# A change to a kernel

A Trainium2 kernel in raw Bass. Each change is traced through the code before it is run; then its result is given, and at the end why.

## The inputs

From the reference program:

~~~python
kernel_name = 'mk_xattn_seq_d1_seqx_r2_9a43aa'
~~~

The reference program's inputs, by name, type and shape:

~~~text
x: float32 [8, 512, 1024]
ctx_2048: float32 [8, 512, 1024]
mask_Bx1xSxS2_ff0: float32 [8, 1, 512, 512]
L0_xattn_Wq: float32 [1024, 1024]
L0_xattn_bq: float32 [1024]
L0_xattn_Wk: float32 [1024, 256]
L0_xattn_bk: float32 [256]
L0_xattn_Wv: float32 [1024, 256]
L0_xattn_bv: float32 [256]
L0_xattn_Wo: float32 [1024, 1024]
L0_xattn_bo: float32 [1024]
L0_xattn_gamma: float32 [1024]
L0_xattn_beta: float32 [1024]
~~~

## The kernel

This version passes the check below. Parts that the changes do not touch are left out, as marked.

~~~python
from contextlib import ExitStack
import concourse.bass as bass
from concourse import mybir
F32 = mybir.dt.float32
F32R = mybir.dt.float32r
ALU = mybir.AluOpType
# ... lines 7 to 28 stand in the diff
        put(-0.5, "load_stack")
# ... lines 30 to 39 stand in the diff
        for j in range(2):
            put(1.3 + j, "v_turn", j)
            put(2.2 + j, "v_out", j)
        for st in (2, 3):
            put(6.6 + 2 * (st - 2), "mask_turn", st)
            put(7.6 + 2 * (st - 2), "mask_out", st)
    if g == 7 and more:
        put(-0.7, "load_mask")
        for st in (0, 1):
            put(14.6 + 4 * st, "mask_turn", st)
# ... lines 50 to 57 stand in the diff
            x = first + gap * d
# ... lines 59 to 76 stand in the diff
    if last and g == 5:
        put(3.5, "recip", 0)
    return [e for _, _, e in sorted(at, key=lambda x: (x[0], x[1]))]
def prologue():
    at = []
    for src in range(2):
        at += [("x_load", src, 0), ("x_load", src, 1)]
        for d in range(8):
            at.append(("x_turn", src, d))
            if d + 2 < 8:
                at.append(("x_load", src, d + 2))
            at += [("x_hi", src, d), ("x_lo", src, d)]
        if src == 0:
# ... lines 90 to 99 stand in the diff
                at += [("mask_turn", m - 5), ("mask_out", m - 5)]
            if m >= 7:
                at += [("p1", i) for i in range(4 * (m - 7), min(4 * (m - 6), 16))]
            if m == 10:
                at += [("shift_neg",), ("shift_turn",), ("shift_out",)]
    return at
def attention_kernel(nc, x, ctx, mask, wq, bq, wk, bk, wv, bv, wo, bo, gamma, beta, out):
    B, L, D = x.shape
    S = ctx.shape[1]
    KV = wk.shape[1]
    HD = 32
    NG = KV // HD
    GH = D // KV
    KD = D // P
    LT, ST = L // P, S // P
    SCALE = float(HD) ** -0.5
    EPS = 1e-6
    NB = B
    assert (L, S, GH * HD, NG, KD) == (512, 512, P, 8, 8)
    STEPS = [timeline(g, True, False) for g in range(NG)]
    LAST = [timeline(g, False, True) for g in range(NG)]
    FIRST = prologue()
# ... lines 122 to 133 left out
        for g, step in enumerate(steps):
# ... lines 135 to 146 left out
    def use0(t, key):
        return FIRST0.index(key) + 1 if isinstance(t, int) and t < 0 else 20 * (t + 1) + BODY0.index(key) + 1
# ... lines 149 to 153 left out
    with ExitStack() as stack:
        def sb(name, shape, dt, where=stack):
            return where.enter_context(nc.sbuf_tensor(name, shape, dt))
        def sem(name):
            return stack.enter_context(nc.semaphore(name))
        def dram(name, shape, dt):
            return nc.dram_tensor(name, shape, dt, kind="Internal").ap()
        q_hi_d = dram("q_hi_d", [NB * NG, P, L], F32)
        q_lo_d = dram("q_lo_d", [NB * NG, P, L], F32)
        k_hi_d = dram("k_hi_d", [NB * 2, P, S], F32)
        k_lo_d = dram("k_lo_d", [NB * 2, P, S], F32)
        o_d = dram("o_d", [NB * NG, P, L], F32)
        r_d = dram("r_d", [NB * NG, GH, L], F32)
        ri_d = dram("ri_d", [NB * NG, GH, L], F32)
        w_hi = sb("w_hi", [P, KD, D + 2 * KV], F32R)
        w_lo = sb("w_lo", [P, KD, D + 2 * KV], F32R)
        xT_hi = sb("xT_hi", [P, KD, L], F32R)
        xT_lo = sb("xT_lo", [P, KD, L], F32R)
        x_raw = sb("x_raw", [P, 2, L], F32)
        ident = sb("ident", [P, P], F32)
        ones = sb("ones", [P, HD], F32)
        bq_c = sb("bq_c", [P, NG], F32)
        bq_s = sb("bq_s", [P, NG], F32)
        bkv_c = sb("bkv_c", [P, 4], F32)
        eps_c = sb("eps_c", [P, 1], F32)
# ... lines 179 to 185 stand in the diff
                return sb(name, shape, dt, first_part)
            mask_l = sb1("mask_l", [P, LT, S], F32)
            mask_s = sb1("mask_s", [P, ST, L], F32)
            probs = sb1("probs", [P, 8, L], F32)
# ... lines 190 to 200 stand in the diff
        y_sb = sb("y_sb", [P, 2, D], F32)
        z_sb = sb("z_sb", [P, 2, D], F32)
        bo_b = sb("bo_b", [P, D], F32)
        gamma_b = sb("gamma_b", [P, D], F32)
        beta_b = sb("beta_b", [P, D], F32)
        stats = sb("stats", [P, 2, 6], F32)
        mean_var = sb("mean_var", [P, 2], F32)
        std = sb("std", [P, 1], F32)
        rstd = sb("rstd", [P, 1], F32)
        bank = [stack.enter_context(nc.psum_tensor(f"bank{i}", [P, 512], F32)) for i in range(8)]
        S1, S2, O_ps, R_ps, C = bank[0:2], bank[2:4], bank[4], bank[5], bank[6:8]
        Y = bank[0:4]
        consts_ready = sem("consts_ready")
        biases_in = sem("biases_in")
        bias_scaled = sem("bias_scaled")
        w_in = [sem(f"w_in{i}") for i in range(8)]
        w_hi_done, w_lo_done = sem("w_hi_done"), sem("w_lo_done")
# ... lines 218 to 225 stand in the diff
        p1_done, max_done = sem("p1_done"), sem("max_done")
        neg_hi, neg_lo = sem("neg_hi"), sem("neg_lo")
# ... lines 228 to 234 stand in the diff
        rows_in = sem("rows_in")
        o_in = [sem(f"o_in{i}") for i in range(4)]
        normed, on_hi, on_lo = sem("normed"), sem("on_hi"), sem("on_lo")
        res_in = [sem("res_in0"), sem("res_in1")]
        res_bo = sem("res_bo")
        y_full, y_added = sem("y_full"), sem("y_added")
# ... lines 241 to 257 stand in the diff
            for g in range(NG):
                for e in STEPS[g]:
                    do(0, g, e)
            with eng.Fori(1, NB - 1) as t:
                for g in range(NG):
                    for e in STEPS[g]:
                        do(t, g, e)
            for g in range(NG):
                for e in LAST[g]:
# ... lines 267 to 272 stand in the diff
            if d >= 2:
                return use_c(t, d % 2, ("x_turn", src, d - 2))
            if src == 1:
                return use_c(t, d % 2, ("x_turn", 0, d + 6))
            if isinstance(t, int) and t < 0:
                return 0
            return use_c(t - 1, d % 2, ("x_turn", 1, d + 6))
        def mask_use(t, st):
            if st < 2:
                return use1(t - 1, ("mask_turn", st))
            return use1(t, ("mask_turn", st))
        def w_place(n):
            return (n // 2, (n % 2) * 512) if n < 16 else (n - 16, D)
        def rows_of(a, part):
            cut = NG * (NB - 1)
            r = (a[0:cut] if part == 0 else a[cut:NG * NB]).rearrange("g h l -> (g h l)")
# ... lines 289 to 295 left out
        def _(sp):
# ... lines 297 to 302 left out
            for k, n in enumerate(order):
                if k >= 8:
                    sp.wait_ge(w_lo_done, k - 7)
                for cols, src in w_piece(n):
                    sp.dma_start(probs[:, k % 8, cols], src).then_inc(w_in[k % 8], 16)
                if k == 0:
                    with nc.allow_non_contiguous_dma(reason="bias columns, once"):
                        sp.dma_start(bq_c[:, :], bq.rearrange("(g p) -> p g", p=P)).then_inc(biases_in, 16)
                        sp.dma_start(bkv_c[:, 0:2], bk.rearrange("(g p) -> p g", p=P)).then_inc(biases_in, 16)
                        sp.dma_start(bkv_c[:, 2:4], bv.rearrange("(g p) -> p g", p=P)).then_inc(biases_in, 16)
            def do(t, g, e):
                kind = e[0]
                if kind == "x_load":
                    src, d = e[1], e[2]
                    before = use_of_turn(t, src, d)
                    wait(sp, c_full[d % 2], before)
                    dram_in = (ctx, x)[src][t + 1].rearrange("(a p) d -> p a d", p=P)[:, :, d * P:(d + 1) * P]
                    sp.dma_start(x_raw[:, d % 2, :].rearrange("p (a d) -> p a d", a=LT), dram_in)\
                      .then_inc(x_in[d % 2], 16)
                elif kind == "load_mask":
# ... lines 323 to 341 stand in the diff
                    k_hi, k_lo = (a[kr][k0:k0 + HD, :] for a in (k_hi_d, k_lo_d))
                    for i, (q, k) in enumerate(((q_hi, k_hi), (q_lo, k_hi), (q_hi, k_lo))):
                        sp.dma_start(k_stack[b][HD * i:HD * (i + 1), :].bitcast(F32), k).then_inc(stack_in, 16)
                        sp.dma_start(q_stack[b][HD * i:HD * (i + 1), :, :].bitcast(F32), q).then_inc(stack_in, 16)
                elif kind == "shift_out":
                    G = group(t, g) + 1
                    b = (g + 1) % 2
                    wait(sp, c_free[1], use1(t, ("shift_turn", g)))
# ... lines 350 to 357 stand in the diff
                        sp.wait_ge(wo_lo_done, n - 1)
# ... lines 359 to 375 stand in the diff
            sp.dma_start(beta_b[:, :], beta.rearrange("(a d) -> a d", a=1).broadcast_to([P, D])).then_inc(rows_in, 16)
            def load_o(b, g):
                n = NG * b + g
                wait(sp, on_lo, n - 3)
                sp.dma_start(o_raw[:, g % 4, :], o_d[n]).then_inc(o_in[g % 4], 16)
                for h in range(GH):
                    sp.dma_start(r_inv[HD * h:HD * (h + 1), g % 4, :],
                                 ri_d[n][h:h + 1, :].broadcast_to([HD, L])).then_inc(o_in[g % 4], 16)
            def load_res(b, lt):
                T = LT * b + lt
                wait(sp, y_added, 2 * (T - 1))
                sp.dma_start(x_res[:, lt % 2, :], x[b, lt * P:(lt + 1) * P, :]).then_inc(res_in[lt % 2], 16)
            def store(b, lt):
                T = LT * b + lt
                sp.wait_ge(z_done, T + 1)
                sp.dma_start(out[b, lt * P:(lt + 1) * P, :], z_sb[:, lt % 2, :]).then_inc(z_stored[lt % 2], 16)
            sp.wait_ge(ri_stored, 16)
            for g in range(NG):
                load_o(0, g)
                if g == 3:
                    load_res(0, 0)
                    load_res(0, 1)
# ... lines 398 to 417 stand in the diff
        def _(pool):
            nc.gpsimd.memset(ident[:, :], 0.0).then_inc(consts_ready, 1)
            nc.gpsimd.memset(ones[:, :], 1.0).then_inc(consts_ready, 1)
            nc.gpsimd.memset(eps_c[:, :], EPS).then_inc(consts_ready, 1)
            for i in range(2):
                pool.wait_ge(consts_ready, 3 + i)
                nc.gpsimd.memset(k_stack[i][96:98, :].bitcast(F32), 1.0).then_inc(consts_ready, 1)
# ... lines 425 to 430 stand in the diff
                nc.gpsimd.tensor_tensor(w_lo[:, k, c:c + 512], x_raw[:, n % 2, :],
                                        w_hi[:, k, c:c + 512].bitcast(F32), ALU.subtract).then_inc(wo_lo_done, 1)
            def lo(b, g, odd):
                n = NG * b + g
                _, d_lo = halves(odd)
                d_hi, _ = halves(odd)
                pool.wait_ge(on_hi, n + 1)
                nc.gpsimd.tensor_tensor(d_lo[:, g, :], o_raw[:, g % 4, :], d_hi[:, g, :].bitcast(F32),
                                        ALU.subtract).then_inc(on_lo, 1)
            def residual(b, lt):
                T = LT * b + lt
                pool.wait_ge(res_in[lt % 2], 16 * (2 * b + lt // 2 + 1))
                nc.gpsimd.tensor_tensor(x_res[:, lt % 2, :], x_res[:, lt % 2, :], bo_b[:, :], ALU.add)\
                  .then_inc(res_bo, 1)
# ... lines 445 to 447 left out
            def batch_rows(b, odd, more):
                for lt in range(LT):
                    residual(b, lt)
                    if more:
                        lo(b + 1, 2 * lt, 1 - odd)
                        lo(b + 1, 2 * lt + 1, 1 - odd)
            with pool.Fori(0, NB // 2 - 1) as p:
                batch_rows(2 * p, 0, True)
                batch_rows(2 * p + 1, 1, True)
            batch_rows(NB - 2, 0, True)
            batch_rows(NB - 1, 1, False)
        @block.scalar
        def _(act):
            order = list(range(16, 24)) + list(range(16))
            count = [0] * 8
            for k, n in enumerate(order):
                count[k % 8] += 32 if n >= 16 else 16
                act.wait_ge(w_in[k % 8], count[k % 8])
                d, c = w_place(n)
                nc.scalar.activation(w_hi[:, d, c:c + 512], probs[:, k % 8, :], ACT.Copy).then_inc(w_hi_done, 1)
            act.wait_ge(biases_in, 48)
            nc.scalar.mul(bq_s[:, :], bq_c[:, :], SCALE).then_inc(bias_scaled, 1)
            act.wait_ge(bias_scaled, 1)
            def do(t, g, e):
                kind = e[0]
# ... lines 473 to 497 stand in the diff
                    wait(act, pv_done, 4 * NG * t)
                    nc.scalar.activation(v_sb[:, :, j * P:(j + 1) * P],
                                         C[1][:, :].rearrange("p (s d) -> p s d", s=ST), ACT.Copy)\
                      .then_inc(c_free[1], 1)
                elif kind == "mask_out":
                    st = e[1]
                    act.wait_ge(c_full[1], use1(t, ("mask_turn", st)))
                    nt = t + 1 if g == 7 else t
                    wait(act, masked, 128 * nt - 16 + 4 * st + 4 if not (isinstance(nt, int) and nt == 0) else 0)
                    nc.scalar.activation(mask_s[:, st, :], C[1][:, :], ACT.Copy).then_inc(c_free[1], 1)
                elif kind == "shift_out":
                    G = group(t, g) + 1
                    act.wait_ge(c_full[1], use1(t, ("shift_turn", g)))
                    wait(act, shift_in, 32 * G)
                    nc.scalar.activation(shift_rows[:, :], C[1][0:32, 0:P], ACT.Copy).then_inc(c_free[1], 1)
                elif kind == "p2":
                    i = e[1]
# ... lines 515 to 536 stand in the diff
                act.wait_ge(normed, n + 1)
                wait(act, y_full, 8 * (b - 1) if not (isinstance(b, int) and b == 0) else 0)
                nc.scalar.activation(d_hi[:, g, :], o_raw[:, g % 4, :], ACT.Copy).then_inc(on_hi, 1)
            def root(b, lt):
                T = LT * b + lt
                act.wait_ge(y_mv, T + 1)
                nc.scalar.activation(std[:, :], mean_var[:, 1:2], ACT.Sqrt, bias=eps_c[:, :]).then_inc(y_std, 1)
            for g in range(NG):
                hi(0, g, 0)
            def batch_rows(b, odd, more):
                for lt in range(LT):
                    if more:
                        hi(b + 1, 2 * lt, 1 - odd)
                        hi(b + 1, 2 * lt + 1, 1 - odd)
                    root(b, lt)
            batch_rows(0, 0, True)
            batch_rows(1, 1, True)
            with act.Fori(1, NB // 2 - 1) as p:
                batch_rows(2 * p, 0, True)
                batch_rows(2 * p + 1, 1, True)
            batch_rows(NB - 2, 0, True)
            batch_rows(NB - 1, 1, False)
        @block.vector
        def _(dve):
            order = list(range(16, 24)) + list(range(16))
            for k, n in enumerate(order):
                dve.wait_ge(w_hi_done, k + 1)
                d, c = w_place(n)
                nc.vector.tensor_tensor(w_lo[:, d, c:c + 512], probs[:, k % 8, :],
                                        w_hi[:, d, c:c + 512].bitcast(F32), ALU.subtract).then_inc(w_lo_done, 1)
            def do(t, g, e):
# ... lines 568 to 589 stand in the diff
                                                   scale=1.0, scalar=LOWEST, op0=ALU.add, op1=ALU.max,
                                                   accum_out=row_max[:, i:i + 1]).then_inc(max_done, 1)
                elif kind == "shift_neg":
                    G = group(t, g) + 1
                    dve.wait_ge(max_done, 16 * (G + 1))
                    if not (isinstance(t, int) and t < 0):
                        pt, pg = (t, g - 1) if g > 0 else (t - 1, NG - 1)
                        dve.wait_ge(c_full[1], use1(pt, ("shift_turn", pg)))
                    nc.vector.tensor_scalar(shift[:, 0:16], row_max[:, :], -1.0, None, ALU.mult).then_inc(neg_hi, 1)
                    dve.wait_ge(neg_hi, G + 1)
                    nc.vector.scalar_tensor_tensor(out=shift[:, 16:32], in0=row_max[:, :], scalar=-1.0,
                                                   in1=shift[:, 0:16].bitcast(F32), op0=ALU.mult, op1=ALU.subtract)\
                      .then_inc(neg_lo, 1)
                elif kind == "p2":
                    i = e[1]
                    st = i // 4
                    n = 16 * group(t, g) + i
                    if g == 0 and i % 4 == 0:
                        dve.wait_ge(c_free[1], mask_use(t, st))
                    dve.wait_ge(p2_done, n + 1)
                    nc.vector.tensor_tensor(S2[i % 2][:, :], S2[i % 2][:, :], mask_s[:, st, :], ALU.add)\
                      .then_inc(masked, 1)
                elif kind == "recip":
                    dve.wait_ge(r_in, 16)
                    nc.vector.reciprocal(sums[:, 0:EARLY], sums[:, 0:EARLY]).then_inc(r_done, 1)
            walk(dve, do)
            dve.wait_ge(r_in, 32)
            nc.vector.reciprocal(sums[:, EARLY:], sums[:, EARLY:]).then_inc(r_done, 1)
# ... lines 618 to 624 left out
            def rows(b, lt):
# ... lines 626 to 628 left out
                for c in range(2):
                    dve.wait_ge(y_full, 2 * T + c + 1)
                    nc.vector.tensor_tensor(y_sb[:, i, c * 512:(c + 1) * 512], Y[2 * i + c][:, :],
                                            x_res[:, i, c * 512:(c + 1) * 512], ALU.add).then_inc(y_added, 1)
# ... lines 633 to 635 left out
                dve.wait_ge(wo_hi_done, 16)
# ... lines 637 to 639 left out
                wait(dve, z_stored[i], 16 * (2 * b + lt // 2))
                nc.vector.scalar_tensor_tensor(out=z_sb[:, i, :], in0=y_sb[:, i, :], scalar=mean_var[:, 0:1],
                                               in1=gamma_b[:, :], op0=ALU.subtract, op1=ALU.mult).then_inc(y_cen, 1)
# ... lines 643 to 646 left out
                nc.vector.scalar_tensor_tensor(out=z_sb[:, i, :], in0=z_sb[:, i, :], scalar=rstd[:, :],
                                               in1=beta_b[:, :], op0=ALU.mult, op1=ALU.add).then_inc(z_done, 1)
            def batch_rows(b, more):
                for lt in range(LT):
                    if more:
                        norm(b + 1, 2 * lt)
                        norm(b + 1, 2 * lt + 1)
                    rows(b, lt)
# ... lines 655 to 659 left out
        def _(pe):
            pe.wait_ge(consts_ready, 6)
            def do(t, g, e):
                kind = e[0]
                if kind == "x_turn":
                    src, d = e[1], e[2]
                    c = d % 2
                    n = use_c(t, c, ("x_turn", src, d))
                    pe.wait_ge(x_in[c], 16 * (8 * (t + 1) + 4 * src + d // 2 + 1))
                    wait(pe, c_free[c], n - 1)
                    for a in range(LT):
                        mm = nc.tensor.transpose(C[c][:, a * P:(a + 1) * P], x_raw[:, c, a * P:(a + 1) * P],
                                                 ident[:, :])
                    mm.then_inc(c_full[c], 1)
                elif kind == "mm":
                    m, a, b = e[1], e[2], e[3]
                    col = D + m * P if m < 4 else (m - 4) * P
                    if a == 0:
# ... lines 678 to 681 left out
                        wait(pe, c_free[0], use0(t, ("mm", m)) - 1)
                        if m in (0, 4):
                            for c in range(2):
                                pe.wait_ge(c_free[c], use_c(t, c, ("x_turn", m // 4, 6 + c)))
                    for n in range(a, b):
                        d, part = n // 3, n % 3
                        w = (w_lo, w_hi, w_hi)[part]
                        xx = (xT_hi, xT_lo, xT_hi)[part]
                        mm = nc.tensor.matmul(C[0][:, :], w[:, d, col:col + P], xx[:, d, :],
                                              start=(n == 0), stop=(n == 23))
                    if b == 24:
                        mm.then_inc(c_full[0], 1)
                elif kind == "v_turn":
                    j = e[1]
                    n = use1(t, e)
                    wait(pe, c_free[1], n - 1)
                    if j == 0:
                        pe.wait_ge(c_free[0], use0(t - 1, ("mm", 3)))
                    for s in range(ST):
                        mm = nc.tensor.transpose(C[1][:, s * P:(s + 1) * P], vT_sb[:, j, s * P:(s + 1) * P],
                                                 ident[:, :])
                    mm.then_inc(c_full[1], 1)
                elif kind == "mask_turn":
                    st = e[1]
                    n = use1(t, e)
                    wait(pe, c_free[1], n - 1)
                    if st == 0:
                        pe.wait_ge(mask_in, 16 * (t + 2))
                    for a in range(LT):
                        mm = nc.tensor.transpose(C[1][:, a * P:(a + 1) * P], mask_l[:, a, st * P:(st + 1) * P],
                                                 ident[:, :])
                    mm.then_inc(c_full[1], 1)
                elif kind == "shift_turn":
                    G = group(t, g) + 1
                    wait(pe, c_free[1], use1(t, ("shift_turn", g)) - 1)
                    pe.wait_ge(neg_lo, G + 1)
                    nc.tensor.transpose(C[1][0:32, 0:P], shift[:, :].bitcast(F32), ident[:, :])\
                      .then_inc(c_full[1], 1)
                elif kind == "p1":
                    i = e[1]
                    G = group(t, g) + 1
                    b = (g + 1) % 2
                    h, lt = i // 4, i % 4
                    if i == 0:
                        pe.wait_ge(stack_in, 96 * (G + 1))
                    wait(pe, max_done, 16 * G + i - 1)
                    nc.tensor.matmul(S1[i % 2][:, :], q_stack[b][0:96, h, lt * P:(lt + 1) * P], k_stack[b][0:96, :],
                                     start=True, stop=True).then_inc(p1_done, 1)
                elif kind == "p2":
                    i = e[1]
                    G = group(t, g)
                    b = g % 2
                    st, h = i // 4, i % 4
                    if i == 0:
                        pe.wait_ge(shift_in, 32 * (G + 1))
                    wait(pe, exp_done, 16 * G + i - 1)
                    nc.tensor.matmul(S2[i % 2][:, :], k_stack[b][0:98, st * P:(st + 1) * P], q_stack[b][0:98, h, :],
# ... lines 739 to 761 stand in the diff
                pe.wait_ge(on_lo, NG * (b + 1))
                for lt in range(LT):
                    T = LT * b + lt
                    i = lt % 2
                    for c in range(2):
                        if isinstance(b, int) and b == 0 and lt < 2:
                            pe.wait_ge(exp_done, 16 * NG * NB)
                            pe.wait_ge(max_done, 16 * NG * NB)
                        else:
                            pe.wait_ge(y_added, 2 * (T - 2) + c + 1)
                        for k in range(KD):
                            for n, (o, w) in enumerate(((d_hi, w_lo), (d_lo, w_hi), (d_hi, w_hi))):
                                mm = nc.tensor.matmul(Y[2 * i + c][:, :], o[:, k, lt * P:(lt + 1) * P],
                                                      w[:, k, c * 512:(c + 1) * 512],
                                                      start=(k == 0 and n == 0), stop=(k == KD - 1 and n == 2))
                        mm.then_inc(y_full, 1)
# ... lines 778 to 784 left out
def kernel(**inputs):
# ... lines 786 to 791 left out
    for name in _INS:
        a = _np.ascontiguousarray(inputs[name])
        arrays[f"in_{name}_dram"] = a
        args.append(nc.dram_tensor(f"in_{name}_dram", a.shape, _mybir.dt.from_np(a.dtype), kind="ExternalInput").ap())
    shape = inputs["x"].shape
    args.append(nc.dram_tensor("out_0_dram", shape, _mybir.dt.float32, kind="ExternalOutput").ap())
# ... lines 798 to 800 left out
~~~

## The check

Each version is built for the chip and then run in the instruction-level simulator with its race detector on. The run must end, and the outputs must be finite and agree with the reference within bounds. A version can fail by a data race, a semaphore race, a deadlock, NaN or inf, wrong values, a read of memory that it has not written, or a refusal by the build. The simulator fills memory that was never written with NaN and refuses most reads of bytes that still belong to an earlier tile.

## Change 1, to the kernel above

~~~diff
--- before.py
+++ after.py
@@ -7,22 +7,17 @@
 ACT = mybir.ActivationFunctionType
 P = 128
 LOWEST = -3.4028234e38
+HEAD, TAIL = 5, 7
 def timeline(g, project, last):
     at = []
     def put(pos, *entry):
         at.append((pos, len(at), entry))
     more = not (last and g == 7)
-    p2_at, p1_at = [], []
-    pos = 0
-    for _ in range(6):
-        p2_at.append(pos)
-        pos += 1
-    for n in range(21):
-        (p2_at if n % 4 == 3 else p1_at).append(pos)
-        pos += 1
-    for _ in range(5):
-        p2_at.append(pos)
-        pos += 1
+    mixed = 32 - HEAD - TAIL
+    inner = 16 - HEAD - TAIL
+    p2_at = list(range(HEAD)) + [HEAD + (mixed * (n + 1)) // (inner + 1) - 1 for n in range(inner)] + \
+        list(range(32 - TAIL, 32))
+    p1_at = [pos for pos in range(32) if pos not in p2_at]
     for i, x in enumerate(p2_at):
         put(x, "p2", i)
     if more:
@@ -30,10 +25,12 @@
         for i, x in enumerate(p1_at):
             put(x, "p1", i)
         put(p1_at[-1] + 0.4, "shift_neg")
-        put(29.5, "shift_turn")
-        put(30.5, "shift_out")
+        put(p2_at[-TAIL] + 0.6, "shift_turn")
+        put(p2_at[-TAIL + 1] + 0.6, "shift_out")
     put(p2_at[1] + 0.1, "pv_before")
-    put(p2_at[3] + 0.1, "out_group")
+    put(p2_at[2] + 0.1, "out_before")
+    put(p2_at[3] + 0.1, "sums_before")
+    put(p2_at[7] + 0.1, "sums_out_before")
     for st in range(3):
         put(p2_at[4 * st + 5] + 0.1, "pv", st)
     if g == 0:
@@ -50,8 +47,8 @@
             put(16.6 + 4 * st, "mask_out", st)
     if project and g in (0, 3):
         src = g // 3
-        first = 11.0 if g == 0 else 1.0
-        gap = (31.0 - first - 3) / 8
+        first = 11.0 if g == 0 else 3.0
+        gap = (31.0 - first - 1) / 8
         for d in range(2):
             put(-0.4, "x_load", src, d)
         for d in range(8):
@@ -59,18 +56,24 @@
             put(x, "x_turn", src, d)
             if d + 2 < 8:
                 put(x + 0.01, "x_load", src, d + 2)
-            put(x + 1.2, "x_hi", src, d)
-            put(x + 1.9, "x_lo", src, d)
+            put(x + 1.0, "x_hi", src, d)
+            put(x + 1.5, "x_lo", src, d)
     if project and g in (1, 2, 4, 5, 6, 7):
-        j0 = 2 * (g - 1) if g < 3 else 4 + 2 * (g - 4)
-        for a in range(2):
-            m = j0 + a
-            for n in range(12):
-                put(16 * a + n + 0.5, "mm", m, 2 * n, 2 * n + 2)
-            kind = "v_keep" if m in (2, 3) else "split"
-            put(16 * a + 12.7, kind, m)
-            if kind == "split":
-                put(16 * a + 14.2, "split_lo", m)
+        m = 2 * (g - 1) if g < 3 else 4 + 2 * (g - 4)
+        where = [-0.2] * 6
+        for pos in range(32):
+            alone = pos < HEAD or pos >= 32 - TAIL
+            where += [pos + 0.5] * (2 if alone else 1)
+        where = where[:24] + where[-24:]
+        for n in range(0, 48, 2):
+            put(where[n], "mm", m + n // 24, n % 24, n % 24 + 2)
+        put(where[23] + 0.7, "keep", m, 0)
+        put(where[23] + 1.4, "split", m, 0)
+    if g in (2, 3, 5, 6, 7, 0) and (project or g == 0):
+        m = {2: 1, 3: 3, 5: 5, 6: 7, 7: 9, 0: 11}[g]
+        back = 1 if g == 0 else 0
+        put(0.6, "keep", m, back)
+        put(1.2, "split", m, back)
     if last and g in (1, 2, 3, 4):
         for n in range(4):
             put(4.5 + 7 * n, "wo_hi_lo", 4 * (g - 1) + n)
@@ -90,10 +93,7 @@
             at.append(("load_mask",))
         for m in (range(4) if src == 0 else range(4, 12)):
             at.append(("mm", m, 0, 24))
-            if m in (2, 3):
-                at.append(("v_keep", m))
-            else:
-                at += [("split", m), ("split_lo", m)]
+            at += [("keep", m, 0), ("split", m, 0)]
             if m == 4:
                 at.append(("load_stack",))
             if m in (5, 6):
@@ -179,7 +179,9 @@
         row_max = sb("row_max", [P, 4 * GH], F32)
         shift = sb("shift", [P, 2 * 4 * GH], F32R)
         shift_rows = sb("shift_rows", [2 * 4 * GH, P], F32R)
-        sums = sb("sums", [P, NG * NB * GH * L // P], F32)
+        vT_sb = sb("vT_sb", [P, 2, S], F32)
+        sums = vT_sb[:, :, :].rearrange("p a s -> p (a s)")
+        assert NG * NB * GH * L // P == 2 * S
         EARLY = NG * (NB - 1) * GH * L // P
         with ExitStack() as first_part:
             def sb1(name, shape, dt):
@@ -190,11 +192,10 @@
             q_stack = [sb1(f"q_stack{i}", [98, GH, L], F32R) for i in range(2)]
             k_stack = [sb1(f"k_stack{i}", [98, S], F32R) for i in range(2)]
             v_sb = sb1("v_sb", [P, ST, KV], F32)
-            vT_sb = sb1("vT_sb", [P, 2, S], F32)
+            part = sb1("part", [P, L], F32)
             part_hi = sb1("part_hi", [P, L], F32R)
-            part_lo = sb1("part_lo", [P, L], F32R)
-            o_sb = sb1("o_sb", [P, L], F32)
-            r_sb = sb1("r_sb", [P, L], F32)
+            acc = sb1("acc", [P, GH, L], F32)
+            out_sb = sb1("out_sb", [P, L], F32)
         o_raw = sb("o_raw", [P, 4, L], F32)
         r_inv = sb("r_inv", [P, 4, L], F32)
         x_res = sb("x_res", [P, 2, D], F32)
@@ -218,8 +219,8 @@
         x_in = [sem("x_in0"), sem("x_in1")]
         c_full = [sem("c_full0"), sem("c_full1")]
         c_free = [sem("c_free0"), sem("c_free1")]
-        hi_done = sem("hi_done")
-        biased = sem("biased")
+        x_hi_done = sem("x_hi_done")
+        part_hi_done, part_lo_done = sem("part_hi_done"), sem("part_lo_done")
         qk_stored = sem("qk_stored")
         mask_in = sem("mask_in")
         stack_in = sem("stack_in")
@@ -228,7 +229,8 @@
         shift_in = sem("shift_in")
         p2_done, masked, exp_done = sem("p2_done"), sem("masked"), sem("exp_done")
         pv_done = sem("pv_done")
-        o_out, o_stored = sem("o_out"), sem("o_stored")
+        acc_done, sum_done = sem("acc_done"), sem("sum_done")
+        o_out, r_out, out_stored = sem("o_out"), sem("r_out"), sem("out_stored")
         wo_in = [sem("wo_in0"), sem("wo_in1")]
         wo_hi_done, wo_lo_done = sem("wo_hi_done"), sem("wo_lo_done")
         r_in, r_done, ri_stored = sem("r_in"), sem("r_done"), sem("ri_stored")
@@ -241,17 +243,18 @@
         y_stat, y_mv, y_std, y_rstd, y_cen = (sem(n) for n in ("y_stat", "y_mv", "y_std", "y_rstd", "y_cen"))
         z_done = sem("z_done")
         z_stored = [sem("z_stored0"), sem("z_stored1")]
-        HI_PER_BATCH = 16 + 2 + 8
-        HI_ORDER = [e for e in FIRST if e[0] in ("x_hi", "split")]
-        assert HI_ORDER == [e for step in STEPS for e in step if e[0] in ("x_hi", "split")]
-        SPLITS = [e[1] for e in HI_ORDER if e[0] == "split"]
-        def hi_no(t, e):
-            return HI_PER_BATCH * (t + 1) + HI_ORDER.index(e) + 1
+        SPLITS = [0, 1, 4, 5, 6, 7, 8, 9, 10, 11]
+        def x_hi_no(t, src, d):
+            return 2 * KD * (t + 1) + KD * src + d + 1
         def split_no(t, m):
             return 10 * (t + 1) + SPLITS.index(m) + 1
         def wait(eng, s, value):
             if not (isinstance(value, int) and value <= 0):
                 eng.wait_ge(s, value)
+        def counted_ahead(eng, *values):
+            for v in values:
+                if not isinstance(v, int):
+                    eng.lower_val(v)
         def walk(eng, do):
             for e in FIRST:
                 do(-1, NG - 1, e)
@@ -267,6 +270,10 @@
                     do(NB - 1, g, e)
         def group(t, g):
             return NG * t + g
+        def first(t, g):
+            return isinstance(t, int) and t == 0 and g == 0
+        def made_before(t, e):
+            return isinstance(t, int) and t == 0 and e[2] == 1
         def use_c(t, c, key):
             return use0(t, key) if c == 0 else use1(t, key)
         def use_of_turn(t, src, d):
@@ -323,19 +330,21 @@
                     wait(sp, max_done, 128 * (t + 1))
                     sp.dma_start(mask_l[:, :, :], mask[t + 1, 0].rearrange("(a p) s -> p a s", p=P))\
                       .then_inc(mask_in, 16)
-                elif kind == "split_lo":
-                    m = e[1]
-                    wait(sp, c_free[0], use0(t, ("mm", m)))
+                elif kind == "split" and e[1] not in (2, 3) and not made_before(t, e):
+                    m, nt = e[1], t - e[2]
+                    sp.wait_ge(part_lo_done, split_no(nt, m))
                     hi_dst, lo_dst = (k_hi_d, k_lo_d) if m < 2 else (q_hi_d, q_lo_d)
-                    row = 2 * (t + 1) + m if m < 2 else NG * (t + 1) + m - 4
+                    row = 2 * (nt + 1) + m if m < 2 else NG * (nt + 1) + m - 4
                     sp.dma_start(hi_dst[row], part_hi[:, :].bitcast(F32)).then_inc(qk_stored, 16)
-                    sp.dma_start(lo_dst[row], part_lo[:, :].bitcast(F32)).then_inc(qk_stored, 16)
+                    sp.dma_start(lo_dst[row], part[:, :]).then_inc(qk_stored, 16)
                 elif kind == "load_stack":
                     G = group(t, g) + 1
                     b = (g + 1) % 2
-                    wait(sp, p2_done, 16 * (G - 1))
                     nt, ng = (t, g + 1) if g + 1 < NG else (t + 1, 0)
-                    wait(sp, qk_stored, 32 * split_no(nt - 1, 4 + ng))
+                    counts = 16 * (G - 1), 32 * split_no(nt - 1, 4 + ng)
+                    counted_ahead(sp, *counts)
+                    wait(sp, p2_done, counts[0])
+                    wait(sp, qk_stored, counts[1])
                     q_hi, q_lo = (a[G].rearrange("(h d) l -> d h l", h=GH) for a in (q_hi_d, q_lo_d))
                     kr = 2 * nt + ng // 4
                     k0 = HD * (ng % 4)
@@ -350,8 +359,10 @@
                     for r in range(2):
                         sp.dma_start(q_stack[b][96 + r:97 + r, :, :].bitcast(F32),
                                      shift_rows[16 * r:16 * (r + 1), :].bitcast(F32)).then_inc(shift_in, 16)
-                elif kind == "out_group" and not (isinstance(t, int) and t == 0 and g == 0):
-                    store_group(group(t, g) - 1)
+                elif kind == "out_before" and not first(t, g):
+                    store_o(group(t, g) - 1)
+                elif kind == "sums_out_before" and not first(t, g):
+                    store_r(group(t, g) - 1)
                 elif kind == "wo_hi_lo":
                     n = e[1]
                     if n >= 2:
@@ -359,17 +370,20 @@
                     sp.dma_start(x_raw[:, n % 2, :], wo[(n // 2) * P:(n // 2 + 1) * P,
                                                         (n % 2) * 512:(n % 2 + 1) * 512]).then_inc(wo_in[n % 2], 16)
                 elif kind == "recip":
-                    sp.wait_ge(o_stored, 32 * NG * (NB - 1))
+                    sp.wait_ge(out_stored, 32 * NG * (NB - 1))
                     sp.dma_start(sums[:, 0:EARLY], rows_of(r_d, 0)).then_inc(r_in, 16)
                     sp.wait_ge(r_done, 1)
                     sp.dma_start(rows_of(ri_d, 0), sums[:, 0:EARLY]).then_inc(ri_stored, 16)
-            def store_group(G):
-                sp.wait_ge(o_out, 2 * (G + 1))
-                sp.dma_start(o_d[G], o_sb[:, :]).then_inc(o_stored, 16)
-                sp.dma_start(r_d[G], r_sb[0:P:HD, :]).then_inc(o_stored, 16)
+            def store_o(G):
+                sp.wait_ge(o_out, G + 1)
+                sp.dma_start(o_d[G], out_sb[:, :]).then_inc(out_stored, 16)
+            def store_r(G):
+                sp.wait_ge(r_out, G + 1)
+                sp.dma_start(r_d[G], out_sb[0:P:HD, :]).then_inc(out_stored, 16)
             walk(sp, do)
-            store_group(NB * NG - 1)
-            sp.wait_ge(o_stored, 32 * NG * NB)
+            store_o(NB * NG - 1)
+            store_r(NB * NG - 1)
+            sp.wait_ge(out_stored, 32 * NG * NB)
             sp.dma_start(sums[:, EARLY:], rows_of(r_d, 1)).then_inc(r_in, 16)
             sp.dma_start(bo_b[:, :], bo.rearrange("(a d) -> a d", a=1).broadcast_to([P, D])).then_inc(rows_in, 16)
             sp.dma_start(gamma_b[:, :], gamma.rearrange("(a d) -> a d", a=1).broadcast_to([P, D])).then_inc(rows_in, 16)
@@ -398,20 +412,26 @@
             sp.wait_ge(r_done, 2)
             sp.dma_start(rows_of(ri_d, 1), sums[:, EARLY:]).then_inc(ri_stored, 16)
             sp.wait_ge(ri_stored, 32)
-            def batch_rows(b, more):
+            load_o(1, 0)
+            load_o(1, 1)
+            def batch_rows(b, more, further):
                 for lt in range(LT):
-                    if more:
-                        load_o(b + 1, 2 * lt)
-                        load_o(b + 1, 2 * lt + 1)
+                    if lt < 3 and more:
+                        load_o(b + 1, 2 * lt + 2)
+                        load_o(b + 1, 2 * lt + 3)
+                    if lt == 3 and further:
+                        load_o(b + 2, 0)
+                        load_o(b + 2, 1)
+                    if lt >= 2 and more:
+                        load_res(b + 1, lt - 2)
+                    elif lt < 2:
+                        load_res(b, lt + 2)
                     store(b, lt)
-                    if lt + 2 < LT:
-                        load_res(b, lt + 2)
-                    elif more:
-                        load_res(b + 1, lt - 2)
-            batch_rows(0, True)
-            with sp.Fori(1, NB - 1) as b:
-                batch_rows(b, True)
-            batch_rows(NB - 1, False)
+            batch_rows(0, True, True)
+            with sp.Fori(1, NB - 2) as b:
+                batch_rows(b, True, True)
+            batch_rows(NB - 2, True, False)
+            batch_rows(NB - 1, False, False)
             sp.wait_ge(z_stored[0], 16 * 2 * NB)
             sp.wait_ge(z_stored[1], 16 * 2 * NB)
         @block.gpsimd
@@ -425,6 +445,24 @@
             pool.wait_ge(consts_ready, 5)
             nc.gpsimd.affine_select(out=ident[:, :], in_=ident[:, :], compare_op=ALU.not_equal, fill=1.0, base=0,
                                     pattern=[[-1, P]], channel_multiplier=1).then_inc(consts_ready, 1)
+            def do(t, g, e):
+                kind = e[0]
+                if kind == "split" and e[1] not in (2, 3) and not made_before(t, e):
+                    pool.wait_ge(part_hi_done, split_no(t - e[2], e[1]))
+                    nc.gpsimd.tensor_tensor(part[:, :], part[:, :], part_hi[:, :].bitcast(F32), ALU.subtract)\
+                      .then_inc(part_lo_done, 1)
+                elif kind == "p2" and e[1] >= 4:
+                    i = e[1]
+                    G = group(t, g)
+                    st, h = i // 4, i % 4
+                    if st == 1 and h == 0:
+                        wait(pool, sum_done, G)
+                    if st >= 2:
+                        pool.wait_ge(acc_done, 12 * G + 4 * (st - 2) + h + 1)
+                    pool.wait_ge(exp_done, 16 * G + i + 1)
+                    nc.gpsimd.tensor_tensor(acc[:, h, :], probs[:, h, :] if st == 1 else acc[:, h, :],
+                                            probs[:, 4 * (st % 2) + h, :], ALU.add).then_inc(acc_done, 1)
+            walk(pool, do)
             for n in range(16):
                 pool.wait_ge(wo_hi_done, n + 1)
                 k, c = n // 2, (n % 2) * 512
@@ -473,25 +511,21 @@
                 if kind == "x_hi":
                     src, d = e[1], e[2]
                     act.wait_ge(c_full[d % 2], use_c(t, d % 2, ("x_turn", src, d)))
-                    nc.scalar.activation(xT_hi[:, d, :], C[d % 2][:, :], ACT.Copy).then_inc(hi_done, 1)
-                elif kind == "split":
-                    m = e[1]
-                    act.wait_ge(c_full[0], use0(t, ("mm", m)))
-                    n = split_no(t, m)
-                    if m < 2:
-                        nc.scalar.activation(C[0][:, :], C[0][:, :], ACT.Identity, bias=bkv_c[:, m:m + 1])\
-                          .then_inc(biased, 1)
+                    nc.scalar.activation(xT_hi[:, d, :], C[d % 2][:, :], ACT.Copy).then_inc(x_hi_done, 1)
+                elif kind == "keep" and not made_before(t, e):
+                    m, nt = e[1], t - e[2]
+                    act.wait_ge(c_full[0], use0(nt, ("mm", m)))
+                    if m in (2, 3):
+                        nc.scalar.activation(vT_sb[:, m - 2, :], C[0][:, :], ACT.Identity, bias=bkv_c[:, m:m + 1])\
+                          .then_inc(c_free[0], 1)
                     else:
-                        nc.scalar.activation(C[0][:, :], C[0][:, :], ACT.Identity, scale=SCALE,
-                                             bias=bq_s[:, m - 4:m - 3]).then_inc(biased, 1)
-                    act.wait_ge(biased, n)
-                    wait(act, qk_stored, 32 * (n - 1))
-                    nc.scalar.activation(part_hi[:, :], C[0][:, :], ACT.Copy).then_inc(hi_done, 1)
-                elif kind == "v_keep":
-                    m = e[1]
-                    act.wait_ge(c_full[0], use0(t, ("mm", m)))
-                    nc.scalar.activation(vT_sb[:, m - 2, :], C[0][:, :], ACT.Identity, bias=bkv_c[:, m:m + 1])\
-                      .then_inc(c_free[0], 1)
+                        wait(act, qk_stored, 32 * (split_no(nt, m) - 1))
+                        scale, bias = (1.0, bkv_c[:, m:m + 1]) if m < 2 else (SCALE, bq_s[:, m - 4:m - 3])
+                        nc.scalar.activation(part[:, :], C[0][:, :], ACT.Identity, scale=scale, bias=bias)\
+                          .then_inc(c_free[0], 1)
+                elif kind == "split" and e[1] not in (2, 3) and not made_before(t, e):
+                    act.wait_ge(c_free[0], use0(t - e[2], ("mm", e[1])))
+                    nc.scalar.activation(part_hi[:, :], part[:, :], ACT.Copy).then_inc(part_hi_done, 1)
                 elif kind == "v_out":
                     j = e[1]
                     act.wait_ge(c_full[1], use1(t, ("v_turn", j)))
@@ -515,22 +549,30 @@
                     n = 16 * group(t, g) + i
                     act.wait_ge(masked, n + 1)
                     wait(act, pv_done, 4 * group(t, g) + i // 4 - 1)
+                    st, h = i // 4, i % 4
+                    wait(act, acc_done, 12 * group(t, g) + (h - 7, h - 3, h + 1, h + 1)[st])
                     nc.scalar.activation(probs[:, i % 8, :], S2[i % 2][:, :], ACT.Exp).then_inc(exp_done, 1)
-                elif kind == "out_group" and not (isinstance(t, int) and t == 0 and g == 0):
-                    out_group(group(t, g) - 1)
+                elif kind == "out_before" and not first(t, g):
+                    out_o(group(t, g) - 1)
+                elif kind == "sums_out_before" and not first(t, g):
+                    out_r(group(t, g) - 1)
                 elif kind == "wo_hi_lo":
                     n = e[1]
                     act.wait_ge(wo_in[n % 2], 16 * (n // 2 + 1))
                     k, c = n // 2, (n % 2) * 512
                     act.wait_ge(c_full[0], 20 * NB)
                     nc.scalar.activation(w_hi[:, k, c:c + 512], x_raw[:, n % 2, :], ACT.Copy).then_inc(wo_hi_done, 1)
-            def out_group(G):
+            def out_o(G):
                 act.wait_ge(pv_done, 4 * (G + 1))
-                wait(act, o_stored, 32 * G)
-                nc.scalar.activation(o_sb[:, :], O_ps[:, :], ACT.Copy).then_inc(o_out, 1)
-                nc.scalar.activation(r_sb[:, :], R_ps[:, :], ACT.Copy).then_inc(o_out, 1)
+                wait(act, out_stored, 32 * G)
+                nc.scalar.activation(out_sb[:, :], O_ps[:, :], ACT.Copy).then_inc(o_out, 1)
+            def out_r(G):
+                act.wait_ge(sum_done, G + 1)
+                act.wait_ge(out_stored, 32 * G + 16)
+                nc.scalar.activation(out_sb[:, :], R_ps[:, :], ACT.Copy).then_inc(r_out, 1)
             walk(act, do)
-            out_group(NB * NG - 1)
+            out_o(NB * NG - 1)
+            out_r(NB * NG - 1)
             def hi(b, g, odd):
                 n = NG * b + g
                 d_hi, _ = halves(odd)
@@ -568,22 +610,16 @@
                 kind = e[0]
                 if kind == "x_lo":
                     src, d = e[1], e[2]
-                    dve.wait_ge(hi_done, hi_no(t, ("x_hi", src, d)))
+                    dve.wait_ge(x_hi_done, x_hi_no(t, src, d))
                     nc.vector.tensor_tensor(xT_lo[:, d, :], C[d % 2][:, :], xT_hi[:, d, :].bitcast(F32),
                                             ALU.subtract).then_inc(c_free[d % 2], 1)
-                elif kind == "split_lo":
-                    m = e[1]
-                    dve.wait_ge(hi_done, hi_no(t, ("split", m)))
-                    nc.vector.tensor_tensor(part_lo[:, :], C[0][:, :], part_hi[:, :].bitcast(F32),
-                                            ALU.subtract).then_inc(c_free[0], 1)
                 elif kind == "p1":
                     i = e[1]
                     n = 16 * (group(t, g) + 1) + i
                     h, lt = i // 4, i % 4
                     if i == 0:
                         dve.wait_ge(mask_in, 16 * (t + 2) if g == 7 else 16 * (t + 1))
-                    if not isinstance(n, int):
-                        dve.lower_val(n + 1)
+                    counted_ahead(dve, n + 1)
                     dve.wait_ge(w_hi_done, 24)
                     dve.wait_ge(p1_done, n + 1)
                     nc.vector.tensor_tensor_reduce(out=S1[i % 2][:, :], in0=S1[i % 2][:, :], in1=mask_l[:, lt, :],
@@ -739,23 +775,30 @@
                                      start=True, stop=True).then_inc(p2_done, 1)
                 elif kind == "pv":
                     pv(t, group(t, g), g, e[1])
-                elif kind == "pv_before" and not (isinstance(t, int) and t == 0 and g == 0):
+                elif kind == "sums_before" and not first(t, g):
+                    sums_over_keys(group(t, g) - 1)
+                elif kind == "pv_before" and not first(t, g):
                     pv(t, group(t, g) - 1, (g - 1) % NG, 3)
             def pv(t, G, g, st):
                 pe.wait_ge(exp_done, 16 * G + 4 * st + 4)
                 if st == 0:
-                    wait(pe, o_out, 2 * G)
+                    wait(pe, o_out, G)
                     if g == 0:
                         pe.wait_ge(c_free[1], use1(t, ("v_turn", 1)))
                 for h in range(GH):
                     mm = nc.tensor.matmul(O_ps[HD * h:HD * (h + 1), :], v_sb[:, st, HD * g:HD * (g + 1)],
                                           probs[:, 4 * (st % 2) + h, :], start=(st == 0), stop=(st == ST - 1))
+                mm.then_inc(pv_done, 1)
+            def sums_over_keys(G):
+                pe.wait_ge(acc_done, 12 * (G + 1))
+                wait(pe, r_out, G)
                 for h in range(GH):
-                    mm = nc.tensor.matmul(R_ps[HD * h:HD * (h + 1), :], ones[:, :], probs[:, 4 * (st % 2) + h, :],
-                                          start=(st == 0), stop=(st == ST - 1))
-                mm.then_inc(pv_done, 1)
+                    mm = nc.tensor.matmul(R_ps[HD * h:HD * (h + 1), :], ones[:, :], acc[:, h, :],
+                                          start=True, stop=True)
+                mm.then_inc(sum_done, 1)
             walk(pe, do)
             pv(NB - 1, NB * NG - 1, NG - 1, 3)
+            sums_over_keys(NB * NG - 1)
             pe.wait_ge(wo_lo_done, 16)
             def batch_rows(b, odd):
                 d_hi, d_lo = halves(odd)
~~~

### Trace

1. Hunks in order:
   - `timeline` gets new p2/p1 positions from HEAD=5 and TAIL=7.
   - `shift_turn`, `shift_out` and the output events move, and `out_group` becomes `out_before`, `sums_before`, `sums_out_before`.
   - The x_turn schedule changes.
   - mm pieces are spread through `where`, and the second product's `keep`/`split` move to the next step.
   - The prologue uses `keep`/`split`.
   - `sums` becomes a view of `vT_sb`; `part`, `acc` [P,4,512] and `out_sb` replace `part_lo`, `o_sb`, `r_sb`.
   - Semaphores `x_hi_done`, `part_hi_done`, `part_lo_done`, `acc_done`, `sum_done`, `r_out`, `out_stored` appear.
   - The sync queue's stores and the tail's prefetch order change.
   - gpsimd gains a walk with `split` and p2 additions.
   - ScalarE, VectorE and TensorE follow these events.

2. Positions. With HEAD=5, TAIL=7: `mixed`=20, `inner`=4. p2_at = 0,1,2,3,4,8,12,16,20,25..31, which is 16 entries. p1_at is the other 16, ending at 24. So `shift_neg` is at 24.4, `shift_turn` at 25.6, `shift_out` at 26.6. All indices used into p2_at are in range.

3. Space, in bytes per partition. Lasting: w 98304, xT 32768, x_raw 4096, vT_sb 4096, ident 512, ones 128, bias columns and eps 84, row_max/shift/shift_rows 704; total 140692. First part: mask_l 8192, mask_s 8192, probs 16384, q_stack 16384, k_stack 4096, v_sb 4096, part 2048, part_hi 2048, acc 8192, out_sb 2048; total 71680. The sum is 212372. The Trainium skill's SBUF page gives about 208 KiB usable, 212992. It fits by a few hundred bytes, with room for padding the few small columns.

4. Is a `probs` slot overwritten while gpsimd still adds from it? Per group, acc_done counts 4 for st=1, 4 for st=2, 4 for st=3. ACT writing slot h at st=0 must follow the previous group's st=2 addition, count 12(G-1)+4+h+1 = 12G+h-7, which is the value in `(h - 7, h - 3, h + 1, h + 1)[st]`. For st=1 the last reader is st=3: 12G+h-3. For st=2 and 3 the reader is st=1 of the same group: 12G+h+1. The pv reader is held by `4 * group(t, g) + i // 4 - 1`. All four cases match.

5. `acc` and R_ps. Gpsimd's first st=1 write waits `sum_done` ≥ G, so the row-sum matmuls of G-1 are over. `sums_over_keys` waits `acc_done` 12(G+1) and `r_out` G, so R_ps has been copied out. `out_sb` alternates: out_o waits `out_stored` 32G, out_r waits 32G+16, and store_r is issued only after `r_out`; one DMA at a time feeds that semaphore.

6. Does the early reciprocal load into `sums` hit a live `vT_sb`? The load waits `out_stored` for 32*NG*(NB-1). The last of those stores follows `r_out`, which follows `sum_done` from TensorE at 3.1 of step (NB-1, 0). The v_turns there stand at 1.3 and 2.3. The tensor engine page says matmuls complete in program order, and a transpose is a matmul, so the last reads are over.

7. `part`: keep waits `qk_stored` 32*(split_no-1); split waits the keep's own c_free[0]; gpsimd waits `part_hi_done`; the sync queue waits `part_lo_done`. That chain is complete, and both sources of the gpsimd subtraction are in SBUF.

8. The mm positions. `where` starts with six entries at -0.2; positions 0..4 add ten, 5..24 add twenty, 25..31 add fourteen: 50 in all. The first 24 run from -0.2 to 12.5; the last 24 are indices 26..49, from 15.5 to 31.5. So product m runs from -0.2, its `keep` is at 13.2 and `split` at 13.9; product m+1 runs from 15.5 to 31.5, and its `keep` is in the following step at 0.6.

9. Can product m+1 start in one step? At 15.5 TensorE waits c_free[0] for the keep at 13.2. ACT before 13.2 needs p2 0..6, at 0..12 on TensorE, all issued before 15.5. This one clears.

10. Can the next step's product start? Take t=0. Step g=1 runs mm 0 and mm 1 into `C[0]`; mm 1 ends at 31.5. Step g=2 has m = 2*(2-1) = 2, and its event ("mm", 2, 0, 2) is at -0.2. With a == 0 TensorE executes `wait(pe, c_free[0], use0(t, ("mm", m)) - 1)`, which asks for every earlier C[0] use to be freed, mm 1 included.

11. Who frees mm 1? Only the ACT `keep` with m=1, `put(0.6, "keep", m, back)` in step g=2; back=0, so `made_before` does not skip it. ACT walks the same sorted list, so ("p2", 0) at position 0 comes before it. That ACT event executes `act.wait_ge(masked, n + 1)` with n = 16*2 = 32, so masked ≥ 33.

12. Who makes masked 33? VectorE's p2 event for group 2, i=0, after `dve.wait_ge(p2_done, n + 1)`, p2_done ≥ 33. That increment is on TensorE's ("p2", 0) of g=2, at position 0, behind the mm event at -0.2 on the same in-order stream.

13. The cycle: TensorE at mm 2 waits for ACT's keep of 1; ACT stands at p2 0 waiting for VectorE; VectorE waits for TensorE's p2 0, which is behind mm 2. Could another increment make up the c_free[0] count? The c_free[0] increments are VectorE's x_lo and ACT's keep; the next x_turn on C[0] is at g=3, behind the same TensorE stall. The counting lists and four lines of the mm branch are left out, but the printed wait needs all earlier uses, and a smaller count would let mm 2 overwrite C[0] before it is kept.

14. Does something stop earlier? In the prologue `keep` and `split` follow each whole mm directly, so C[0] is freed before the next product. Step g=0 of t=0 has no mm; its m=11 keep is skipped by `made_before`. In g=1, mm 0 follows x_turns freed by x_lo, the last at about 29.1 of g=0. Nothing printed fails before g=2.

15. The tail. load_o(1, 0) and (1, 1) precede the loop; each trip then loads two groups ahead, and batch NB-2 stops the further loads. The order stays consecutive, though it is never reached.

16. Weighing: the buffer handovers close, and space is tight but fits. The stall at t=0, g=2 does not depend on timing, and recurs in form at g=5, 6 and 7. The forecast is a deadlock with TensorE waiting on c_free[0].

Verdict before the run: it deadlocks (chance of passing: 4 in 100).

### Result

The version deadlocked.

~~~text
DeadlockException: Deadlock detected!
simulate(): machine quiescent with 23 timeline(s) still parked — deadlock:
  core 0 I-1642: parked on SemWait { wait: SyncWait { sync_type: semaphore, id: 120, ant_name: Some("part_hi_done"), wait_mode: sem_ge_imm, wait_value: Some(12), wait_reg: None }, receive_overhead_ns: 35 }
  core 0 I-227: parked on SemWait { wait: SyncWait { sync_type: semaphore, id: 121, ant_name: Some("part_lo_done"), wait_mode: sem_ge_imm, wait_value: Some(12), wait_reg: None }, receive_overhead_ns: 0 }
  core 0 I-3302: parked on SemWait { wait: SyncWait { sync_type: semaphore, id: 131, ant_name: Some("masked"), wait_mode: sem_ge_imm, wait_value: Some(33), wait_reg: None }, receive_overhead_ns: 4 }
  core 0 I-6456: parked on SemWait { wait: SyncWait { sync_type: semaphore, id: 130, ant_name: Some("p2_done"), wait_mode: sem_ge_imm, wait_value: Some(33), wait_reg: None }, receive_overhead_ns: 7 }
  core 0 I-9853: parked on SemWait { wait: SyncWait { sync_type: semaphore, id: 117, ant_name: Some("c_free0"), wait_mode: sem_ge_imm, wait_value: Some(26), wait_reg: None }, receive_overhead_ns: 29 }
[cut]
~~~

## Trying a fix

Steps 10 to 13 hold the fault. The wait for `c_free0` at 26 is TensorE's at product 2, `masked` at 33 ScalarE's, `p2_done` at 33 VectorE's; `part_hi_done` and `part_lo_done` at 12 await product 1's split. The carried `keep` must precede both ("p2", 0) and the -0.2 pieces.

~~~diff
--- before.py
+++ after.py
@@ -73,5 +73,5 @@
         m = {2: 1, 3: 3, 5: 5, 6: 7, 7: 9, 0: 11}[g]
         back = 1 if g == 0 else 0
-        put(0.6, "keep", m, back)
+        put(-0.3, "keep", m, back)
         put(1.2, "split", m, back)
     if last and g in (1, 2, 3, 4):
~~~

At -0.3 ScalarE meets the carried keep after the previous step's p2 15. It then needs only the product that TensorE ended at 31.5, and the store of the previous split, issued from 13.9 or earlier. Neither needs the new step's p2 0, so the cycle is open in all six steps. No space, count or C[0] order changes; the split stays at 1.2. The remaining risk is a fault in later, never reached steps or in the left-out lines. Chance of passing: 86 in 100.

The patched version deadlocked.

~~~text
DeadlockException: Deadlock detected!
simulate(): machine quiescent with 45 timeline(s) still parked — deadlock:
  core 0 I-12651: parked on DeviceAcquire { device: Engine { engine: PE, component: WAIT_STAGE }, role: OTHER, parts: DeviceParts { mask: 65535, mode: 0 } }
  core 0 I-12651: parked on SemWait { wait: SyncWait { sync_type: semaphore, id: 132, ant_name: Some("exp_done"), wait_mode: sem_ge_imm, wait_value: Some(921), wait_reg: None }, receive_overhead_ns: 29 }
  core 0 I-12653: parked on DeviceAcquire { device: Engine { engine: PE, component: WAIT_STAGE }, role: OTHER, parts: DeviceParts { mask: 65535, mode: 0 } }
  core 0 I-12655: parked on DeviceAcquire { device: Engine { engine: PE, component: WAIT_STAGE }, role: OTHER, parts: DeviceParts { mask: 65535, mode: 0 } }
[cut]
~~~

### A second try, on top of the first

The first fault is gone; a second one, which it hid, now shows in the last batch. The message, cut after four entries, has TensorE wait for `exp_done` ≥ 921 = 16*57 + 10 - 1: p2 10 of group 57, batch 7 step 1. ScalarE has not done p2 8, at 20. Before it, at 18.5, stands `wo_hi_lo` 2, which needs the load in `wo_in[0]`. The sync queue first waits `wo_lo_done` ≥ 1. Only gpsimd raises that, in `for n in range(16)`, which the change left behind its new `walk(pool, do)`. That walk needs `exp_done` of later p2 steps, so it cannot end. The repair has to make the sixteen subtractions inside the walk, at their own events, as ScalarE does; placing the loop before the walk would stop `acc_done` and `part_lo_done`.

~~~diff
--- before.py
+++ after.py
@@ -463,10 +463,11 @@
                     nc.gpsimd.tensor_tensor(acc[:, h, :], probs[:, h, :] if st == 1 else acc[:, h, :],
                                             probs[:, 4 * (st % 2) + h, :], ALU.add).then_inc(acc_done, 1)
+                elif kind == "wo_hi_lo":
+                    n = e[1]
+                    pool.wait_ge(wo_hi_done, n + 1)
+                    k, c = n // 2, (n % 2) * 512
+                    nc.gpsimd.tensor_tensor(w_lo[:, k, c:c + 512], x_raw[:, n % 2, :],
+                                            w_hi[:, k, c:c + 512].bitcast(F32), ALU.subtract).then_inc(wo_lo_done, 1)
             walk(pool, do)
-            for n in range(16):
-                pool.wait_ge(wo_hi_done, n + 1)
-                k, c = n // 2, (n % 2) * 512
-                nc.gpsimd.tensor_tensor(w_lo[:, k, c:c + 512], x_raw[:, n % 2, :],
-                                        w_hi[:, k, c:c + 512].bitcast(F32), ALU.subtract).then_inc(wo_lo_done, 1)
             def lo(b, g, odd):
                 n = NG * b + g
~~~

Gpsimd now meets subtraction n in the same place of its walk as the load and the ScalarE copy. Load n needs only subtraction n - 2, two events earlier, and every other wait points to an earlier position too, so the last batch can end. The sixteen events keep their order and `wo_lo_done` still reaches 16; no space changes. The tail, with its new prefetch order, and its values have not run yet and could hide a further fault. Chance of passing: 86 in 100.

The patched version passed the check.

The run confirms both cures together. The first edit alone deadlocked, the second was not run alone, and the patched version was not run on a chip. "must precede both" is too strong: with the pieces at -0.2, coming before ScalarE's p2 0 is enough. Of the six steps with a carried `keep`, only steps 2, 5, 6 and 7 had the cycle. "has to make the sixteen subtractions inside the walk" is too narrow: the walk of another engine could hold them too. "every other wait points to an earlier position" is false: p2's waits share a position.

## Why change 1 failed

The rule comes from the code: each stream is in order, so a wait may not depend on something behind it in its own stream, through any other engine. Before the change `C[0]` was freed in the product's own step, by `v_keep` at 12.7 or 28.7 or by `split_lo` at 14.2 or 30.2, ahead of the next product.

The second rule is the same with a whole walk in between. Before the change gpsimd had no walk, so its `for n in range(16):` could serve the sync queue's `sp.wait_ge(wo_lo_done, n - 1)` while the other engines walked the last batch. With a walk in front, and the sync queue's waits for it kept inside the sync queue's own walk, that work has to stand inside it or move to the walk of another engine.

A chip would hang too, since the Trainium skill's tensor engine page has MATMULs start in program order and ScalarE and VectorE strict FIFO.

The trace in hindsight. The forecast was right. Steps 8 and 10 to 13 decided it. The message settles step 13's doubt over the left-out mm lines. Step 16's "the buffer handovers close" is too broad: it holds for those of steps 4 to 7, not for `x_raw` in the last batch.

One fault was missed: step 1 notes "gpsimd gains a walk", but the loop behind that walk was not traced.

Step 15 says that the tail is never reached; the patched version reached it, and its new prefetch order passed.

To carry over. When work on in-order engines is moved, check that the event that a wait needs does not stand, on its own engine, behind something that the waiting engine issues only after the wait. When an engine gains a long walk, check whether another engine waits, during that walk, for work left after it.
